# A change to a kernel

A Trainium2 kernel in raw Bass. Each change is traced through the code before it is run; then its result is given, and at the end why.

## The inputs

The reference program's inputs, by name, type and shape:

~~~text
L0_attn_a_x: float32 [32, 256, 128]
L0_attn_a_Wq: float32 [128, 128]
L0_attn_a_Wk: float32 [128, 128]
L0_attn_a_Wq2: float32 [128, 128]
L0_attn_a_Wk2: float32 [128, 128]
L0_attn_a_Wv: float32 [128, 128]
L0_attn_a_Wproj: float32 [128, 128]
L0_attn_b_W_charge: float32 [1, 128]
L0_attn_b_b_charge: float32 [1]
L0_attn_b_W_shell: float32 [64, 128]
L0_attn_b_b_shell: float32 [64]
L0_attn_b_omega: float32 [32, 64]
L0_attn_b_rff_bias: float32 [32]
L0_attn_b_W_combine: float32 [64, 320]
L0_attn_b_W_v: float32 [128, 128]
L0_attn_b_b_v: float32 [128]
L0_attn_b_W_out: float32 [128, 128]
L0_attn_b_b_out: float32 [128]
L0_attn_b_log_temp: float32 []
L0_ffn_centroids: float32 [8, 128]
L0_ffn_ln_g: float32 [128]
L0_ffn_ln_b: float32 [128]
L0_ffn_w1: float32 [8, 128, 512]
L0_ffn_b1: float32 [8, 512]
L0_ffn_w2: float32 [8, 512, 128]
L0_ffn_b2: float32 [8, 128]
~~~

## The kernel

This version passes the check below. Parts that the changes do not touch are left out, as marked.

~~~python
import math
from contextlib import ExitStack
import concourse.bass as bass
from concourse import mybir
F32 = mybir.dt.float32
BF16 = mybir.dt.bfloat16
I32 = mybir.dt.int32
U32 = mybir.dt.uint32
U16 = mybir.dt.uint16
ALU = mybir.AluOpType
ACT = mybir.ActivationFunctionType
AX = mybir.AxisListType
P = 128
D = 128
B, T = 32, 256
TOKENS = B * T
# ... lines 17 to 20 left out
E = 8
CAP = TOKENS // E
F = 512
FC = F // P
SLOTS = CAP // P
# ... lines 26 to 32 left out
CANDS = 15
# ... lines 34 to 40 left out
def wait_apart(eng, semaphore, value, passed):
    eng.wait_ge(semaphore, value)
    eng.sem_inc(passed, 1)
# ... lines 44 to 58 left out
def build(nc, d):
    with ExitStack() as whole:
        def keep(name, shape, dt=F32):
            return whole.enter_context(nc.sbuf_tensor(name, shape, dt))
        k = {
# ... lines 64 to 68 left out
            "high_key": keep("high_key", [P, E, TILES], U16),
            "low_key": keep("low_key", [P, E, TILES], U16),
# ... lines 71 to 77 left out
            "place": keep("place", [P, 2 * SLOTS, TILES], BF16),
            "eighth": keep("eighth", [P, 2 * SLOTS, TILES], BF16),
# ... lines 80 to 98 left out
        k["scores"] = keep("scores", [P, E, TILES])
        norm_rows = nc.dram_tensor("norm_rows", (TOKENS, WIDTH), F32, kind="Internal").ap()
        ffn_rows = nc.dram_tensor("ffn_rows", (TOKENS, D), F32, kind="Internal").ap()
        b2_parts = nc.dram_tensor("b2_parts", (3, E * D), BF16, kind="Internal").ap()
        phase(nc, attention_a, d, k)
        phase(nc, normalise_for_experts, d, k, norm_rows, 0)
        phase(nc, experts, d, k, norm_rows, ffn_rows, b2_parts, 0)
        phase(nc, attention_b, d, k, ffn_rows)
# ... lines 107 to 110 left out
def load_constants(sp, d, k, cent_cleared):
# ... lines 112 to 114 left out
    sp.dma_start(k["cent"][:, 0:E], d["centroids_t"]).then_inc(k["norm_consts"], 16)
    for name in ("digits", "weight", "before", "lanes", "place", "eighth"):
        sp.dma_start(k[name][:], d["c_" + name]).then_inc(k["consts"], 16)
    def wide(name, n):
        return d[name].rearrange("(a b) -> a b", a=1).broadcast_to([P, n])
    w_all, b_all = k["w_all"], k["b_all"]
    for dst, src in ((w_all[:, 0:SHELL], d["w_shell_t"]), (w_all[:, SHELL:SHELL + 1], d["w_charge_t"]),
# ... lines 122 to 126 left out
                     (k["temp"][:], d["L0_attn_b_log_temp"].broadcast_to([P, 1])), (k["decay"][:], d["c_decay"]),
# ... lines 128 to 130 left out
def attention_a(nc, sem, d, k):
# ... lines 132 to 135 left out
    GROUPS = [(0, 1, 0), (1, 1, 0), (0, 1, 1), (1, 1, 1), (0, 0, 0), (0, 0, 1)]
    LAG = 3
    DIAGONAL = [n for n, (keys, queries, half) in enumerate(GROUPS) if keys == queries]
# ... lines 139 to 143 left out
    with ExitStack() as ctx:
# ... lines 145 to 222 left out
        def at(n, count=1):
            return slice(n, n + count) if isinstance(n, int) else bass.ds(n, count)
        def later(g):
            return not isinstance(g, int) or g > 0
        with nc.Block() as block:
# ... lines 228 to 236 left out
            def _(pool):
# ... lines 238 to 246 left out
                def mask(g, n):
                    for b in range(2):
                        pool.wait_ge(patt_done, 2 * (STEPS * g + n) + b + 1)
                        pool.tensor_tensor(patt[n % LAG][:, b, :, :], patt[n % LAG][:, b, :, :], causal[:, None, :].broadcast_to([P, 4, P]),
# ... lines 251 to 356 left out
            def _(dve):
# ... lines 358 to 388 left out
                def rotate(g, t):
# ... lines 390 to 393 left out
                    dve.tensor_tensor(straight[:, t, :, :], src, rope[:, t, 0, None, :].broadcast_to([P, 4 * H, DH]),
                                      ALU.mult).then_inc(terms_done, 1)
                    for a in range(2):
                        here, there = slice(a * DH // 2, (a + 1) * DH // 2), slice((1 - a) * DH // 2, (2 - a) * DH // 2)
                        dve.tensor_tensor(crossed[:, t, :, there], src[:, :, here], rope[:, t, 1, None, here].broadcast_to([P, 4 * H, DH // 2]),
# ... lines 399 to 441 left out
            def _(pe):
                pe.wait_ge(ident_loaded, 16)
                pe.wait_ge(qk_loaded, 16 * 5)
                def turn_xn(g):
# ... lines 446 to 450 left out
                    for t in range(PER):
                        mm = pe.transpose(p_misc[:, t * P:(t + 1) * P], xn[:, t, :], k["ident"][:])
                    mm.then_inc(xt_done, 1)
                def projection(g, t):
# ... lines 455 to 459 left out
                    for c in range(4):
                        mm = pe.matmul(p_turn[32 * c:32 * c + 32, :], xn_t[:, t * P + 32 * c:t * P + 32 * c + 32],
                                       w_qk[:].rearrange("p s q n e -> p (s q n e)"), start=True, stop=True)
                    mm.then_inc(proj_done, 1)
                def values(g):
# ... lines 465 to 467 left out
                    for t in range(PER):
                        for c in range(4):
                            mm = pe.matmul(p_misc[32 * c:32 * c + 32, T + t * P:T + (t + 1) * P],
                                           xn_t[:, t * P + 32 * c:t * P + 32 * c + 32], w_v[:], start=True, stop=True)
                    mm.then_inc(v_done, 1)
                def turn_side(g, side):
# ... lines 474 to 476 left out
                    for half in range(HALVES):
                        for t in range(PER):
                            at_col = (half * PER + t) * P
                            mm = pe.transpose(p_turn[:, at_col:at_col + P], roped[:, t, side, half, :], k["ident"][:])
                    mm.then_inc(turned, 1)
                def scores(g, par, n):
                    keys, queries, half = GROUPS[n]
# ... lines 484 to 489 left out
                    for kind in range(KINDS):
                        for b in range(2):
# ... lines 492 to 495 left out
                            pe.matmul(out[:], k_t[par][rows, half, keys * P:(keys + 1) * P],
                                      q_t[par][rows, half, :, queries * P:(queries + 1) * P],
                                      start=True, stop=True).then_inc(second_done if kind else first_done, 1)
                def z(g, par, n):
                    keys, queries, half = GROUPS[n]
# ... lines 501 to 508 left out
                    for b in range(2):
                        for c in range(4):
                            h = 4 * (2 * half + b) + c
                            begins = n in (0, 4) and b == 0
                            ends = n in (3, 5) and b == 1
                            mm = pe.matmul(p_z[32 * c:32 * c + 32, queries * P:(queries + 1) * P], v[par][:, keys, 32 * h:32 * h + 32],
                                           patt[n % LAG][:, b, c, :], start=begins, stop=ends)
                    mm.then_inc(z_done, 1)
                def output(g):
                    pe.wait_ge(z_copied, g + 1)
                    pe.wait_ge(v_copied, PER * min(g + 3, B) if isinstance(g, int) else PER * g + 3 * PER)
                    for t in range(PER):
                        for c in range(4):
                            mm = pe.matmul(p_misc[32 * c:32 * c + 32, t * P:(t + 1) * P], z_t[:, t * P + 32 * c:t * P + 32 * c + 32],
                                           w_proj[:], start=True, stop=True)
                    mm.then_inc(y_done, 1)
# ... lines 525 to 565 left out
def normalise_for_experts(nc, sem, d, k, norm_rows, layer):
    tag = f"n{layer}"
    steps = TILES // GROUP
    NB = 4
    with ExitStack() as ctx:
# ... lines 571 to 618 left out
        def at(n, count=1):
            return slice(n, n + count) if isinstance(n, int) else bass.ds(n, count)
        with nc.Block() as block:
# ... lines 622 to 654 left out
            def _(dve):
# ... lines 656 to 682 left out
                def place(g, par):
                    dve.wait_ge(scores_turned, g + 3)
                    dve.tensor_scalar(scores[:, :, at(GROUP * g, GROUP)], p_sct[par][:, 0:P].rearrange("p (j e) -> p e j", j=GROUP)[:, 0:E, :],
# ... lines 686 to 701 left out
            def _(pe):
                pe.wait_ge(k["norm_consts"], 16 * 3)
                def turn_rows(g, b):
                    pe.wait_ge(norm_done, GROUP * g + GROUP)
                    pe.wait_ge(copied, g + 1)
                    for j in range(GROUP):
                        mm = pe.transpose(p_t[b % 2][:, j * P:(j + 1) * P], norm[b % NB][:, j, 0:D], k["ident"][:])
                    mm.then_inc(turned, 1)
# ... lines 710 to 715 left out
                def turn(g, b, i):
# ... lines 717 to 720 left out
                    for j in range(GROUP):
                        mm = pe.matmul(p_sc[b % 2][32 * j:32 * j + 32, 0:P], k["cent"][:], norm_t[b % 2][:, j, :], start=True, stop=True)
                    mm.then_inc(scored, 1)
# ... lines 724 to 751 left out
def experts(nc, sem, d, k, norm_rows, ffn_rows, b2_parts, layer):
    tag = f"e{layer}"
    per = TILES // CHUNKS
    SPAN = TILES // 8
# ... lines 756 to 758 left out
    with ExitStack() as ctx:
# ... lines 760 to 763 left out
        digits, weight, before = k["digits"], k["weight"], k["before"]
        lanes, place, eighth, consts = k["lanes"], k["place"], k["eighth"], k["consts"]
        ones = sb("ones", [P, P], BF16)
# ... lines 767 to 779 left out
        high_limit = sb("high_limit", [P, 1])
        low_limit = sb("low_limit", [P, 1])
        higher = sb("higher", [P, TILES], BF16)
        level = sb("level", [P, TILES], BF16)
        above = sb("above", [P, TILES], BF16)
        equal = sb("equal", [P, TILES], BF16)
        sure = sb("sure", [P, 1])
        rank = sb("rank", [P, TILES])
        within = sb("within", [P, TILES])
        chosen = [sb(f"chosen{i}", [P, TILES], BF16) for i in range(2)]
        order = sb("order", [P, TILES])
        slot = sb("slot", [P, TILES])
        rounded = sb("rounded", [P, TILES])
        low_b = sb("low_b", [P, TILES], BF16)
        high_b = sb("high_b", [P, TILES], BF16)
        lane_of = sb("lane_of", [P, CHUNKS, LOW, per], BF16)
        sixteenth = sb("sixteenth", [P, HIGH, TILES], BF16)
        tile_is = sb("tile_is", [P, HIGH, TILES], BF16)
        tile_of = sb("tile_of", [P, 2, HIGH, TILES], BF16)
        quarters = sb("quarters", [P, LOW])
        fold = sb("fold", [P, 2, 2, SLOTS])
        tok_hi = sb("tok_hi", [P, SLOTS])
        flip = sb("flip", [P, E - 1, TILES], I32)
        key = sb("key", [P, E - 1, TILES], I32)
        index = [sb(f"index{i}", [P, SLOTS], U32) for i in range(4)]
        w1 = [sb(f"w1_{i}", [P, F]) for i in range(2)]
        w2 = [sb(f"w2_{i}", [P, FC, D]) for i in range(2)]
        b1 = [sb(f"b1_{i}", [P, FC]) for i in range(2)]
        b2_raw = sb("b2_raw", [P, E])
        b2_split = sb("b2_split", [P, 3, E], BF16)
        b2_left = [sb(f"b2_left{i}", [P, E]) for i in range(2)]
        b2_rows = sb("b2_rows", [3, E, D], BF16)
        rows = [sb(f"rows{i}", [P, SLOTS, WIDTH]) for i in range(2)]
        rows_t = sb("rows_t", [P, CAP])
        hid = sb("hid", [P, FC, CAP])
        yb = [sb(f"yb{i}", [P, SLOTS, D]) for i in range(2)]
        p_cnt = ps("p_cnt")
        p_rank = ps("p_rank")
        p_list = ps("p_list")
# ... lines 819 to 824 stand in the diff
        b2_loaded = sem(f"b2_loaded_{tag}")
        b2_step = sem(f"b2_step_{tag}")
        b2_stored = sem(f"b2_stored_{tag}")
        b2_back = sem(f"b2_back_{tag}")
        wl = [sem(f"expert_loaded{i}_{tag}") for i in range(2)]
        reached = sem(f"reached_{tag}")
        counted = sem(f"counted_{tag}")
        sv = sem(f"search_step_{tag}")
        lv = sem(f"list_step_{tag}")
        marked = sem(f"marked_{tag}")
        ranked = sem(f"ranked_{tag}")
        chosen_done = sem(f"chosen_{tag}")
        chosen_ranked = sem(f"chosen_ranked_{tag}")
        lanes_done = sem(f"lanes_done_{tag}")
        tiles_done = sem(f"tiles_done_{tag}")
        parts_done = sem(f"parts_done_{tag}")
        parts_copied = sem(f"parts_copied_{tag}")
        listed = sem(f"listed_{tag}")
        index_done = sem(f"index_done_{tag}")
        gathered = [[sem(f"gathered_{h}_{i}_{tag}") for i in range(2)] for h in range(2)]
        rt_done = sem(f"rows_turned_{tag}")
        rt_copied = sem(f"rows_t_copied_{tag}")
        up_done = sem(f"up_done_{tag}")
        gelu_done = sem(f"gelu_done_{tag}")
        down_done = sem(f"down_done_{tag}")
        y_copied = sem(f"y_copied_{tag}")
        scattered = [sem(f"scattered{i}_{tag}") for i in range(2)]
        wait_passed = sem(f"passed_{tag}")
        keyed = sem(f"keyed_{tag}")
        set_late = sem(f"set_late_{tag}")
        def plan(eng, turn):
            for e in range(E + 2):
                turn(e, e % 2, e // 2)
        def does(e):
            if not isinstance(e, int):
                return True, (e - 1,), True
            lists = () if e == 0 or e > E - 1 else (e - 1,) if e < E - 1 else (e - 1, e)
            return e < E - 1, lists, e >= 2
        def list_of(l, par):
            return index[l % 4]
# ... lines 865 to 870 left out
        with nc.Block() as block:
            @block.sync
            def _(sp):
                def turn(e, par, half):
                    if isinstance(e, int) and e >= E:
                        return
                    at = bass.ds(e, 1) if not isinstance(e, int) else slice(e, e + 1)
                    w1_src = d["L0_ffn_w1"][at, :, :].rearrange("a p f -> (a p) f")
                    w2_src = d["L0_ffn_w2"][at, :, :].rearrange("a (p c) n -> (a p) c n", c=FC)
                    b1_src = d["L0_ffn_b1"][at, :].rearrange("a (p c) -> (a p) c", c=FC)
                    if not isinstance(e, int) or e > 1:
                        sp.wait_ge(y_copied, 2 * e - 2)
                    sp.dma_start(w1[par][:], w1_src).then_inc(wl[par], 16)
                    sp.dma_start(w2[par][:], w2_src).then_inc(wl[par], 16)
                    sp.dma_start(b1[par][:], b1_src).then_inc(wl[par], 16)
                if layer == 0:
                    sp.dma_start(b2_raw[:], d["L0_ffn_b2"].rearrange("e (a j) -> (e a) j", j=E)).then_inc(b2_loaded, 16)
                    sp.wait_ge(b2_step, SPLITS)
                    for part in range(3):
                        sp.dma_start(b2_parts[part, :].rearrange("(a j) -> a j", j=E), b2_split[:, part, :]).then_inc(b2_stored, 16)
                    sp.wait_ge(b2_stored, 16 * 3)
                sp.dma_start(b2_rows[:], b2_parts.rearrange("a (e n) -> a e n", n=D)).then_inc(b2_back, 16)
                plan(sp, turn)
            @block.vector
            def _(dve):
                dve.wait_ge(consts, 16 * 6)
                dve.memset(ones[:], 1.0).then_inc(sv, 1)
                dve.memset(avail[:], 1.0).then_inc(sv, 1)
                dve.tensor_copy(first_cand[:], digits[:, HALF, :, None].broadcast_to([P, CANDS, WIDE])).then_inc(sv, 1)
                dve.memset(count[:, 0:1], float(CAP)).then_inc(sv, 1)
                dve.memset(worth[:, 0, 0:1], 0.0).then_inc(sv, 1)
                dve.tensor_copy(worth[:, :, 1:], weight[:, HALF:PASSES, None].broadcast_to([P, HALF, CANDS])).then_inc(sv, 1)
                late_link = Chain(dve, set_late)
                key_link = Chain(dve, keyed)
                others = k["scores"][:, 1:E, :].bitcast(I32)
                def fold_half(half):
                    dve.tensor_reduce(fold[:, half, :, :], k["ident"][:].rearrange("p (c k h s) -> p h k s c", c=4, k=2, h=2)[:, half, :, :, :],
                                      AX.X, ALU.add).then_inc(set_late, 1)
                def sets_late():
                    return [[lambda: late_link(dve.tensor_copy(table[:], digits[:, HALF:PASSES, :, None].broadcast_to([P, HALF, CANDS, WIDE])))],
# ... lines 911 to 915 left out
                            [lambda: key_link(dve.tensor_copy(k["high_key"][:, 1:E, :], flip[:])),
                             lambda: late_link(dve.tensor_scalar(sixteenth[:, 0:SLOTS, :], eighth[:, 0:SLOTS, :], float(LOW), None, ALU.mult))],
                            [lambda: key_link(dve.tensor_scalar(flip[:], key[:], 0xffff, None, ALU.bitwise_and)),
                             lambda: late_link(dve.tensor_scalar(sixteenth[:, SLOTS:HIGH, :], eighth[:, 0:SLOTS, :], float(LOW), float(LOW * SLOTS),
                                                                 ALU.mult, ALU.add))],
                            [lambda: key_link(dve.tensor_copy(k["low_key"][:, 1:E, :], flip[:]))],
                            [lambda: fold_half(0), lambda: fold_half(1)]]
                dve.wait_ge(sv, SETUP)
                def listing(l, par):
# ... lines 925 to 937 left out
                    def tiles_are():
                        link(dve.tensor_tensor(tile_is[:], high_b[:, None, :].broadcast_to([P, HIGH, TILES]), sixteenth[:],
                                               ALU.is_equal))
                    def tiles():
                        if not isinstance(l, int) or l > 0:
                            dve.wait_ge(listed, l)
                        for kind in range(2):
                            dve.tensor_tensor(tile_of[:, kind, :, :], tile_is[:], place[:, kind * SLOTS, None, :].broadcast_to([P, HIGH, TILES]),
                                              ALU.mult).then_inc(tiles_done, 1)
                    def lane_chunk(c):
                        if c == 0 and (not isinstance(l, int) or l > 0):
                            dve.wait_ge(listed, l)
                        for n in (2 * c, 2 * c + 1):
                            dve.tensor_tensor(lane_of[:, n, :, :], low_b[:, None, n * per:(n + 1) * per].broadcast_to([P, LOW, per]),
                                              lanes[:, 0:LOW, :], ALU.is_equal).then_inc(lanes_done, 1)
                    def copy_parts():
                        dve.wait_ge(parts_done, l + 1)
                        dve.tensor_copy(quarters[:], p_part).then_inc(parts_copied, 1)
                    def result():
                        dve.wait_ge(listed, l + 1)
                        if l >= 4:
                            dve.wait_ge(scattered[l % 2], 16 * SLOTS * (l // 2 - 1))
                        dve.tensor_scalar(tok_hi[:], p_idx[:, 0:SLOTS], float(P), None, ALU.mult).then_inc(index_done, 1)
                        dve.wait_ge(index_done, 2 * l + 1)
                        dve.tensor_tensor(list_of(l, par)[:], tok_hi[:], p_idx[:, SLOTS:2 * SLOTS], ALU.add).then_inc(index_done, 1)
                        assert done[0] == LIST_LINKS, done
                    return slots, parts, tiles_are, tiles, lane_chunk, copy_parts, result
                def turn(e, par, half):
                    seek, lists, _ = does(e)
                    done = [0]
                    def link(ins):
                        done[0] += 1
                        ins.then_inc(sv, 1)
                        dve.wait_ge(sv, SETUP + SEARCH_LINKS * e + done[0])
                    def note(ins):
                        done[0] += 1
                        ins.then_inc(sv, 1)
                    def add_back(c, h):
                        dve.wait_ge(down_done, 2 * c + h + 1)
# ... lines 977 to 986 stand in the diff
                        dve.tensor_scalar(chosen[par][:], avail[:], 0.0, None, ALU.is_gt).then_inc(chosen_done, 1)
                        for l in lists:
                            if l != lists[0]:
                                add_back(e - 3, 1)
                            slots, parts, tiles_are, tiles, lane_chunk, copy_parts, result = listing(l, l % 2)
                            slots(), parts()
                            if l == lists[0]:
                                add_back(e - 3, 0)
                            tiles_are(), tiles()
                            for c in range(CHUNKS // 2):
                                lane_chunk(c)
                            copy_parts(), result()
                        return
                    windows = [[] for _ in range(PASSES)] if e else sets_late()
                    if lists:
                        slots, parts, tiles_are, tiles, lane_chunk, copy_parts, result = listing(lists[0], 1 - par)
                        chunks = [lambda c=c: lane_chunk(c) for c in range(CHUNKS // 2)]
                        windows = [[slots, parts], [tiles_are, chunks[0]], [tiles], chunks[1:3], [chunks[3]], [copy_parts], [result], []]
                    if e >= 3:
                        windows[0].insert(0, lambda: add_back(e - 3, 0))
                        windows[2].append(lambda: add_back(e - 3, 1))
                    low_key = k["low_key"][:, at, :].rearrange("p a n -> p (a n)")
                    link(dve.tensor_tensor(high_of[:], k["high_key"][:, at, :].rearrange("p a n -> p (a n)"), avail[:], ALU.mult))
                    for n in range(PASSES):
                        j, low = n % HALF, n >= HALF
                        c = (cand if j else first_cand)[:, :, None, :].broadcast_to([P, CANDS, TILES // 2 // WIDE, WIDE])
                        keys = low_of if low else high_of
                        for part in range(2):
                            mine = keys[:, part * TILES // 2:(part + 1) * TILES // 2].rearrange("p (a n w) -> p a n w", a=1, w=WIDE)
                            dve.tensor_tensor(reach[:, part, :, :].rearrange("p c (n w) -> p c n w", w=WIDE),
                                              mine.broadcast_to([P, CANDS, TILES // 2 // WIDE, WIDE]), c, ALU.is_ge).then_inc(reached, 1)
                        if n == HALF:
                            note(dve.tensor_scalar(level[:], high_of[:], high_limit[:, 0:1], None, ALU.is_equal))
                        for piece in windows[n]:
                            piece()
                        dve.wait_ge(counted, PASSES * e + n + 1)
                        link(dve.tensor_reduce(count[:, 1:], p_cnt[:, 0:SPAN * CANDS].rearrange("p (c n) -> p c n", c=CANDS), AX.X, ALU.add))
                        reached_to = worth[:, j + 1, 0:1] if j + 1 < HALF else (low_limit if low else high_limit)[:]
# ... lines 1025 to 1030 left out
                            link(dve.scalar_tensor_tensor(level_key[:], high_of[:], high_limit[:, 0:1], low_key, ALU.is_equal, ALU.mult))
                            link(dve.scalar_tensor_tensor(low_of[:], higher[:], 65535.0, level_key[:], ALU.mult, ALU.add))
                    dve.scalar_tensor_tensor(equal[:], low_key, low_limit[:, 0:1], level[:], ALU.is_equal, ALU.mult).then_inc(marked, 1)
                    link(dve.scalar_tensor_tensor(above[:], low_of[:], low_limit[:, 0:1], higher[:], ALU.is_gt, ALU.max,
                                                  accum_out=sure[:]))
                    assert done[0] == MARK_LINKS, done
                    dve.wait_ge(ranked, e + 1)
                    link(dve.tensor_tensor_scan(rank[:], ones_f[:, 0:TILES], p_rank[:, 0:TILES], 0.0, ALU.mult, ALU.add))
                    link(dve.scalar_tensor_tensor(within[:], rank[:], float(CAP), equal[:], ALU.is_lt, ALU.mult))
                    dve.tensor_tensor(chosen[par][:], within[:], above[:], ALU.add).then_inc(chosen_done, 1)
                    dve.wait_ge(chosen_done, e + 1)
                    link(dve.tensor_tensor(avail[:], avail[:], chosen[par][:], ALU.subtract))
                    assert done[0] == SEARCH_LINKS, done
                plan(dve, turn)
            @block.tensor
            def _(pe):
                pe.wait_ge(consts, 16 * 6)
                pe.wait_ge(sv, SETUP)
                def turn(e, par, half):
                    seek, lists, compute = does(e)
                    c = e - 2
                    rest = compute and (not isinstance(e, int) or c > 0)
                    def turn_rows(h):
                        if h == 0:
                            pe.wait_ge(wl[par], 48 * half)
                        pe.wait_ge(gathered[h][par], 16 * SLOTS // 2 * half)
                        if not isinstance(e, int) or c > 0 or h > 0:
                            pe.wait_ge(rt_copied, 2 * c + h)
                        for j in range(4):
                            mm = pe.transpose(p_t[:, j * P:(j + 1) * P], rows[par][:, 4 * h + j, 0:D], k["ident"][:])
                        mm.then_inc(rt_done, 1)
                    def up(m):
                        f, h = m % FC, m // FC
                        pe.wait_ge(rt_copied, 2 * c + h + 1)
                        if m >= 2:
                            pe.wait_ge(gelu_done, 8 * c + m - 1)
                        pe.matmul(p_h[m % 2][:], w1[par][:, f:F:FC], rows_t[:, h * 512:(h + 1) * 512],
                                  start=True, stop=True).then_inc(up_done, 1)
                    def down(t, c=c, par=par):
# ... lines 1070 to 1083 stand in the diff
                        if n == 0:
                            pe.wait_ge(tiles_done, 2 * l + 2)
                        for j in range(2 * per):
                            t = 2 * n * per + j
                            c = j % 4
                            mm = pe.matmul(p_part[32 * c:32 * c + 32, :], tile_of[:, :, :, t].rearrange("p k h -> p (k h)"),
                                           lane_of[:, t // per, :, t % per], start=(t < 4), stop=(t >= TILES - 4))
                        if n == CHUNKS // 2 - 1:
                            mm.then_inc(parts_done, 1)
                    def list_fold(l):
                        pe.wait_ge(parts_copied, l + 1)
                        for half in range(2):
                            mm = pe.matmul(p_idx[64 * half:64 * half + 64, :], quarters[:], fold[:, half, :, :].rearrange("p k s -> p (k s)"),
                                           start=True, stop=True)
                        mm.then_inc(listed, 1)
                    def rank_chosen(l, lpar):
                        pe.wait_ge(chosen_done, l + 1)
                        if not isinstance(l, int) or l > 0:
                            pe.wait_ge(index_done, 2 * l)
                        pe.matmul(p_list[:, 0:TILES], ones[:], chosen[lpar][:], start=True, stop=False)
                        pe.matmul(p_list[:, 0:TILES], before[:], chosen[lpar][:], start=False, stop=False)
                        pe.matmul(p_list[:, 1:TILES], minus_before[:], chosen[lpar][:, 0:TILES - 1], start=False, stop=True).then_inc(chosen_ranked, 1)
                    pieces = [[] for _ in range(PASSES + 2)]
                    turned = [lambda h=h: turn_rows(h) for h in range(2)] if compute else []
                    ups = [lambda m=m: up(m) for m in range(8)] if compute else []
                    downs = [lambda t=t: down(t) for t in range(SLOTS)] if compute else []
                    late = [lambda t=t: down(t, c - 1, 1 - par) for t in range(5, SLOTS)] if rest else []
                    if compute:
                        pieces = [turned[0:1] + late, ups[0:2] + turned[1:2] + ups[2:3], ups[3:6], ups[6:7], ups[7:8], downs[0:1],
                                  downs[1:2], downs[2:3], downs[3:4], downs[4:5]]
                    if isinstance(e, int) and e >= E:
                        pieces[0] = late[0:1] + turned[0:1] + late[1:2] + turned[1:2] + late[2:3]
                        pieces[1] = ups[0:3]
                    if isinstance(e, int) and e == E + 1:
                        pieces.append(downs[5:8])
                    if not seek:
                        for n, piece in enumerate(sum(pieces, [])):
# ... lines 1121 to 1134 stand in the diff
                    if lists:
                        l = lists[0]
                        for n, chunks in ((3, (0, 1, 2)), (4, (3,))):
                            pieces[n] = pieces[n] + [lambda q=q: list_chunk(l, q) for q in chunks]
                        pieces[5] = [lambda: list_fold(l)] + pieces[5]
                    for n in range(PASSES):
                        for q in range(TILES // SPAN):
                            if q % 4 == 0:
                                pe.wait_ge(reached, 2 * PASSES * e + 2 * n + q // 4 + 1)
                            mm = pe.matmul(p_cnt[:, 0:SPAN * CANDS], ones[:],
                                           reach[:, q // 4, :, (q % 4) * SPAN:(q % 4 + 1) * SPAN],
                                           start=(q == 0), stop=(q == TILES // SPAN - 1))
                        mm.then_inc(counted, 1)
                        if not compute:
                            for _ in range(3):
                                pe.matmul(p_h[0][:], ones[:], lanes[:, 0:LOW, :].rearrange("p a n -> p (a n)"), start=True, stop=True)
                        for piece in pieces[n]:
                            piece()
                    if e == 0:
                        pe.wait_ge(set_late, LATE)
                    pe.wait_ge(marked, e + 1)
                    pe.matmul(p_rank[:, 0:TILES], ones[:], equal[:], start=True, stop=False)
                    pe.matmul(p_rank[:, 0:TILES], before[:], equal[:], start=False, stop=False)
                    pe.matmul(p_rank[:, 1:TILES], minus_before[:], equal[:, 0:TILES - 1], start=False, stop=False)
                    pe.wait_ge(sv, SETUP + SEARCH_LINKS * e + MARK_LINKS)
                    pe.matmul(p_rank[:, 0:1], ones_f[:], sure[:, 0:1], start=False, stop=True).then_inc(ranked, 1)
                    for piece in pieces[PASSES]:
                        piece()
                    rank_chosen(e, par)
                    for piece in pieces[PASSES + 1]:
                        piece()
                plan(pe, turn)
            @block.scalar
            def _(act):
                act.wait_ge(k["norm_consts"], 16 * 3)
                def turn(e, par, half):
                    _, _, compute = does(e)
                    if not compute:
# ... lines 1173 to 1181 left out
                    def gelu(m):
                        f, h = m % FC, m // FC
                        act.wait_ge(up_done, 8 * c + m + 1)
                        if later:
                            act.wait_ge(down_done, 2 * c)
                        act.wait_ge(wl[par], 48 * half)
                        act.activation(hid[:, f, h * 512:(h + 1) * 512], p_h[m % 2][:], ACT.Gelu_apprx_tanh,
                                       bias=b1[par][:, f:f + 1]).then_inc(gelu_done, 1)
                    def bring_back():
                        if c >= 2:
                            act.wait_ge(scattered[par], 16 * SLOTS * (c // 2))
                        for j in range(SLOTS):
                            act.activation(yb[par][:, j, :], rows[par][:, j, 0:D], ACT.Identity, bias=rows[par][:, j, D + 1:D + 2],
                                           scale=rows[par][:, j, D:D + 1]).then_inc(added_back, 1)
# ... lines 1196 to 1198 left out
                    copy_rows(1)
                    for m in range(2, 8):
                        gelu(m)
                    bring_back()
                plan(act, turn)
            @block.gpsimd
            def _(pool):
                pool.wait_ge(consts, 16 * 6)
                if layer == 0:
                    link = Chain(pool, b2_step)
                    pool.wait_ge(b2_loaded, 16)
                    link(pool.tensor_copy(b2_split[:, 0, :], b2_raw[:]))
                    link(pool.tensor_tensor(b2_left[0][:], b2_raw[:], b2_split[:, 0, :], ALU.subtract))
                    link(pool.tensor_copy(b2_split[:, 1, :], b2_left[0][:]))
                    link(pool.tensor_tensor(b2_left[1][:], b2_left[0][:], b2_split[:, 1, :], ALU.subtract))
                    link(pool.tensor_copy(b2_split[:, 2, :], b2_left[1][:]))
                def gather(l, lpar):
                    if not isinstance(l, int) or l > 1:
                        pool.wait_ge(rt_done, 2 * l - 2)
                        pool.wait_ge(added_back, SLOTS * (l - 1))
                    wait_apart(pool, index_done, 2 * l + 2, wait_passed)
                    for j in range(SLOTS):
                        pool.indirect_dma_start(rows[lpar][:, j, :], None, norm_rows,
                                                bass.IndirectOffsetOnAxis(ap=list_of(l, lpar)[:, j:j + 1], axis=0)).then_inc(gathered[j // 4][lpar], 16)
                def scatter(c, par, half, h):
                    part = slice(h * SLOTS // 2, (h + 1) * SLOTS // 2)
                    wait_apart(pool, y_copied, 2 * c + h + 1, wait_passed)
                    for j in range(part.start, part.stop):
                        pool.indirect_dma_start(ffn_rows, bass.IndirectOffsetOnAxis(ap=list_of(c, par)[:, j:j + 1], axis=0),
                                                yb[par][:, j, :], None).then_inc(scattered[par], 16)
                def turn(e, par, half):
                    _, lists, compute = does(e)
                    last = len(lists) > 1
                    if compute and (not isinstance(e, int) or e > 2):
                        for h in range(2):
                            scatter(e - 3, 1 - par, half, h)
                            if last:
                                gather(lists[h], lists[h] % 2)
# ... lines 1237 to 1244 stand in the diff
def attention_b(nc, sem, d, k, rows_dram):
    W = FEAT + D
    TURN = 2 * PI
    KC = 3
    steps = TILES // GROUP
    LOADS = (0, 4, 8) + tuple(range(16, TILES + 1, 8))
    EDGES = (0, 4, 8, 16, 32, 48, TILES)
    SHARES = len(EDGES) - 1
    EARLY = steps // 2
    PARTS = ((0, TILES // 2), (TILES // 2, 3 * TILES // 4), (3 * TILES // 4, TILES))
    HEAD = 3
    def share(tile):
        return next(q for q in range(SHARES) if tile < EDGES[q + 1])
    with ExitStack() as ctx:
        def sb(name, shape, dt=F32):
            return ctx.enter_context(nc.sbuf_tensor(f"{name}_ab", shape, dt))
        def ps(name):
            return ctx.enter_context(nc.psum_tensor(f"{name}_ab", [P, 512], F32))
        w_all, w_shell, omega_t, b_shell = k["w_all"], k["w_shell"], k["omega_t"], k["b_shell"]
        b_all, b_rff, temp, c_mag, decay = k["b_all"], k["b_rff"], k["temp"], k["c_mag"], k["decay"]
        w_comb, w_out, b_out, bar, ident_b = k["w_comb"], k["w_out"], k["b_out"], k["bar"], k["ident_b"]
        values = sb("values", [P, TILES, D])
        phases = sb("phases", [P, TILES, 2, RFF])
        powers = sb("powers", [P, TILES, NM])
        eps = sb("eps", [P, 1])
        warm = sb("warm", [P, 1])
        sums = sb("sums", [P, TILES, 2])
        gap = sb("gap", [P, TILES])
        gap2 = sb("gap2", [P, TILES])
        var = sb("var", [P, TILES])
        std = sb("std", [P, TILES])
        small = [sb(f"small{i}", [P, 1]) for i in range(6)]
        bv_wide = sb("bv_wide", [P, P])
        a = [sb(f"a{i}", [P, GROUP, D]) for i in range(2)]
        a_t = [sb(f"a_t{i}", [P, GROUP, P]) for i in range(2)]
        feat = sb("feat", [P, TILES, FEAT])
        sq = [sb(f"sq{i}", [P, GROUP, SHELL]) for i in range(2)]
        ss = sb("ss", [P, TILES])
# ... lines 1283 to 1301 left out
        p_o, p_y, p_pt, p_phi = ps("p_o"), ps("p_y"), ps("p_pt"), ps("p_phi")
        p_t, p_f, p_w = p_tp, [p_s, [p_o, p_y]], p_pt
# ... lines 1304 to 1370 left out
        def at(n, count=1):
            return slice(n, n + count) if isinstance(n, int) else bass.ds(n, count)
        with nc.Block() as block:
# ... lines 1374 to 1386 left out
            def _(pool):
# ... lines 1388 to 1400 left out
                def products(g, par):
                    pool.wait_ge(tpt_done, PER * (g + 1))
                    for t in range(PER):
                        tile = at(PER * g + t)
                        pool.tensor_tensor(tp[par][:, t, 0:NM * 2 * RFF].rearrange("p (m f) -> p m f", m=NM),
                                           phases[:, tile, :, :].rearrange("p a b c -> p a (b c)").broadcast_to([P, NM, 2 * RFF]),
                                           powers[:, tile, :].rearrange("p a m -> p m a").broadcast_to([P, NM, 2 * RFF]),
                                           ALU.mult).then_inc(tp_done, 1)
                def values_and_bias(g, par):
                    pool.wait_ge(o_done, g + 1)
                    pool.tensor_copy(v[par][:], values[:, at(PER * g, PER), :]).then_inc(v_done, 1)
                    pool.tensor_tensor(k["x"][:, at(PER * g, PER), :], k["x"][:, at(PER * g, PER), :],
                                       b_out[:, None, :].broadcast_to([P, PER, D]), ALU.add).then_inc(xb_done, 1)
# ... lines 1414 to 1431 left out
            def _(pe):
# ... lines 1433 to 1438 left out
                def turn_rows(g):
# ... lines 1440 to 1442 left out
                    for j in range(GROUP):
                        mm = pe.transpose(p_t[g % 2][:, j * P:(j + 1) * P], a[g % 2][:, j, :], k["ident"][:])
                    mm.then_inc(turned, 1)
                turn_rows(0)
                for g in range(steps):
# ... lines 1448 to 1452 left out
                    for j in range(GROUP):
                        mm = pe.matmul(p_f[g % 2][j // 2][:, (j % 2) * 256:(j % 2) * 256 + W], a_t[g % 2][:, j, :], w_all[:],
                                       start=True, stop=True)
                        if j % 2:
                            mm.then_inc(made, 1)
                def turn_products(g, par):
                    for t in range(PER):
                        pe.wait_ge(tp_done, PER * g + t + 1)
                        pe.wait_ge(tpt_copied, ROOM + PER * g)
                        for c in range(KC):
                            mm = pe.transpose(p_tp[t][:, c * P:(c + 1) * P], tp[par][:, t, c * P:(c + 1) * P], k["ident"][:])
                        mm.then_inc(tpt_done, 1)
                def combine(g, par):
                    pe.wait_ge(tpt_copied, ROOM + PER * g + PER)
                    pe.wait_ge(phi_copied, ROOM + g)
                    for c in range(KC):
                        mm = pe.matmul(p_phi[:, 0:T], w_comb[:, c, :], tp_t[par][:, c, :], start=(c == 0), stop=(c == KC - 1))
                    mm.then_inc(phi_done, 1)
# ... lines 1471 to 1478 left out
                def turn_probs(g, par):
                    pe.wait_ge(e_done, 2 * g + 2)
                    pe.wait_ge(pt_copied, ROOM + g)
                    for c in range(3):
                        mm = pe.transpose(p_pt[:, c * P:(c + 1) * P], prob[par][:, c * P:(c + 1) * P], k["ident"][:])
                    mm.then_inc(pt_done, 1)
# ... lines 1485 to 1490 left out
                def output(g, par):
                    pe.wait_ge(o_copied, ROOM + g + 1)
                    pe.wait_ge(x_done, 2 * PER + 2 * g)
                    for t in range(PER):
                        mm = pe.matmul(p_y[:, t * D:(t + 1) * D], o_t[par][:, t * P:(t + 1) * P], w_out[:], start=True, stop=True)
                    mm.then_inc(y_done, 1)
# ... lines 1497 to 1516 left out
            def _(act):
# ... lines 1518 to 1535 left out
                def keep_values(g):
                    for half in range(2):
                        act.wait_ge(feat_done, 2 * g + half + 1)
                        part = slice(GROUP * g + 2 * half, GROUP * g + 2 * half + 2)
                        act.activation(values[:, part, :], p_f[g % 2][half][:, :].rearrange("p (t w) -> p t w", t=2)[:, :, FEAT:W],
# ... lines 1541 to 1623 left out
            def _(dve):
# ... lines 1625 to 1627 left out
                dve.tensor_copy(bv_wide[:], k["b_v"][:].broadcast_to([P, P])).then_inc(widened, 1)
# ... lines 1629 to 1666 left out
                def keep_features(g):
                    for half in range(2):
                        dve.wait_ge(made, 2 * g + half + 1)
                        part = slice(GROUP * g + 2 * half, GROUP * g + 2 * half + 2)
                        dve.tensor_tensor(feat[:, part, :], p_f[g % 2][half][:, :].rearrange("p (t w) -> p t w", t=2)[:, :, 0:FEAT],
                                          b_all[:, None, :].broadcast_to([P, 2, FEAT]), ALU.add).then_inc(feat_done, 1)
# ... lines 1673 to 1682 left out
                def angle_steps(n):
# ... lines 1684 to 1686 left out
                    def scaled():
                        dve.tensor_tensor(proj[:, part, :], feat[:, part, SHELL + 1:FEAT],
                                          ss[:, part, None].broadcast_to([P, size, RFF]), ALU.mult).then_inc(step, 1)
                    def offset():
                        dve.wait_ge(step, 1)
                        dve.tensor_tensor(proj[:, part, :], proj[:, part, :], b_rff[:, None, :].broadcast_to([P, size, RFF]),
# ... lines 1693 to 1704 left out
                def raise_charges(side):
# ... lines 1706 to 1712 left out
                    dve.tensor_tensor(powers[:, part, :], powers[:, part, :], c_mag[:, None, :].broadcast_to([P, TILES // 2, NM]),
# ... lines 1714 to 1755 left out
                def add(g, par):
# ... lines 1757 to 1761 left out
                    for t in range(PER):
                        xs = k["x"][:, at(PER * g + t), :].rearrange("p a e -> p (a e)")
                        dve.scalar_tensor_tensor(xs, p_y[:, t * D:(t + 1) * D], rmass[par][:, t:t + 1], xs,
# ... lines 1765 to 1799 left out
def _constants():
# ... lines 1801 to 1817 left out
    c["c_lanes"] = np.broadcast_to(p[None, :, None], (P, P, 8)).astype(bfloat16)
    place = np.zeros((P, 2, SLOTS, TILES), np.float32)
    place[:, 0] = np.arange(TILES)
    place[:, 1] = p[:, None, None]
    c["c_place"] = place.reshape(P, 2 * SLOTS, TILES).astype(bfloat16)
    c["c_eighth"] = np.broadcast_to(np.tile(np.arange(SLOTS), 2)[None, :, None], (P, 2 * SLOTS, TILES)).astype(bfloat16)
# ... lines 1824 to 1849 left out
~~~

## The check

Each version is built for the chip and then run in the instruction-level simulator with its race detector on. The run must end, and the outputs must be finite and agree with the reference within bounds. A version can fail by a data race, a semaphore race, a deadlock, NaN or inf, wrong values, a read of memory that it has not written, or a refusal by the build. The simulator fills memory that was never written with NaN and refuses most reads of bytes that still belong to an earlier tile.

## Change 1, to the kernel above

~~~diff
--- before.py
+++ after.py
@@ -819,6 +819,7 @@
         p_t = ps("p_t")
         p_h = [ps(f"p_h{i}") for i in range(2)]
         p_y = [ps(f"p_y{i}") for i in range(2)]
+        p_last = [p_y[0], p_cnt, p_y[1], p_rank]
         p_part = p_list[:, 2 * TILES:2 * TILES + LOW]
         p_idx = p_list[:, 2 * TILES + LOW:2 * TILES + LOW + 2 * SLOTS]
         added_back = sem(f"rows_back_{tag}")
@@ -977,10 +978,18 @@
                         dve.wait_ge(added_back, SLOTS * c + 4 * h + 4)
                         half_rows = yb[c % 2][:, 4 * h:4 * h + 4, :]
                         dve.tensor_tensor(half_rows, half_rows, p_y[h][:, :].rearrange("p (t n) -> p t n", n=D), ALU.add).then_inc(y_copied, 1)
+                    def add_back_pair(c, q):
+                        dve.wait_ge(down_done, 2 * c + q + 1)
+                        dve.wait_ge(added_back, SLOTS * c + 2 * q + 2)
+                        pair_rows = yb[c % 2][:, 2 * q:2 * q + 2, :]
+                        pair_y = p_last[q][:, 0:2 * D]
+                        dve.tensor_tensor(pair_rows, pair_rows, pair_y.rearrange("p (t n) -> p t n", n=D), ALU.add).then_inc(y_copied, 1)
                     if isinstance(e, int) and e >= E:
-                        for c in (e - 3, e - 2) if e == E + 1 else (e - 3,):
-                            add_back(c, 0)
-                            add_back(c, 1)
+                        add_back(e - 3, 0)
+                        add_back(e - 3, 1)
+                        if e == E + 1:
+                            for q in range(4):
+                                add_back_pair(e - 2, q)
                         return
                     at = bass.ds(e, 1) if not isinstance(e, int) else slice(e, e + 1)
                     if not seek:
@@ -1070,14 +1079,17 @@
                         pe.wait_ge(gelu_done, 8 * c + (4 if t < 4 else 8))
                         if t % 4 == 0 and (not isinstance(c, int) or c > 0):
                             pe.wait_ge(y_copied, 2 * c - 1 + t // 4)
-                        if t % 4 == 0:
+                        group = 2 if c == E - 1 else 4
+                        bank = p_last[t // 2] if c == E - 1 else p_y[t // 4]
+                        if t % group == 0:
                             if c == 0 and t == 0:
                                 pe.wait_ge(b2_back, 16)
-                            pe.matmul(p_y[t // 4][:, :], ones[0:3, :], b2_rows[:, c, None, :].broadcast_to([3, 4, D]), start=True, stop=False)
+                            pe.matmul(bank[:, 0:group * D], ones[0:3, :],
+                                      b2_rows[:, c, None, :].broadcast_to([3, group, D]), start=True, stop=False)
                         for f in range(FC):
-                            mm = pe.matmul(p_y[t // 4][:, (t % 4) * D:(t % 4 + 1) * D], hid[:, f, t * P:(t + 1) * P], w2[par][:, f, :],
-                                           start=False, stop=(t % 4 == 3 and f == FC - 1))
-                        if t % 4 == 3:
+                            mm = pe.matmul(bank[:, (t % group) * D:(t % group + 1) * D], hid[:, f, t * P:(t + 1) * P], w2[par][:, f, :],
+                                           start=False, stop=(t % group == group - 1 and f == FC - 1))
+                        if t % group == group - 1:
                             mm.then_inc(down_done, 1)
                     def list_chunk(l, n):
                         pe.wait_ge(lanes_done, CHUNKS * l + 2 * n + 2)
@@ -1121,14 +1133,14 @@
                             if lists and n == 6:
                                 for q in range(CHUNKS // 2):
                                     list_chunk(E - 2, q)
-                            if lists and n == 7:
+                            if lists and n == 8:
                                 list_fold(E - 2)
-                            if lists and n == 8:
+                            if lists and n == 9:
                                 rank_chosen(E - 1, (E - 1) % 2)
-                            if lists and n == 13:
+                            if lists and n == 15:
                                 for q in range(CHUNKS // 2):
                                     list_chunk(E - 1, q)
-                            if lists and n == 15:
+                            if lists and n == 17:
                                 list_fold(E - 1)
                             piece()
                         return
@@ -1237,8 +1249,11 @@
                     if lists and not last:
                         gather(lists[0], 1 - par)
                     if isinstance(e, int) and e == E + 1:
-                        for h in range(2):
-                            scatter(e - 2, par, half, h)
+                        for q in range(4):
+                            wait_apart(pool, y_copied, 2 * (e - 2) + q + 1, wait_passed)
+                            for j in (2 * q, 2 * q + 1):
+                                pool.indirect_dma_start(ffn_rows, bass.IndirectOffsetOnAxis(ap=list_of(e - 2, par)[:, j:j + 1], axis=0),
+                                                        yb[par][:, j, :], None).then_inc(scattered[par], 16)
                 plan(pool, turn)
                 for par in range(2):
                     pool.wait_ge(scattered[par], 16 * SLOTS * (E // 2))
~~~

### Trace

1. The hunks in order.
 - A list `p_last = [p_y[0], p_cnt, p_y[1], p_rank]`; it allocates nothing.
 - DVE gains `add_back_pair`: `down_done`, `added_back`, `y_copied`, `yb`, the four banks. The branch for e >= E is rewritten.
 - PE `down`: bank, width, start/stop flags and the `down_done` count for c == E-1.
 - PE's turn without a search: the positions 7, 8, 13, 15 become 8, 9, 15, 17.
 - Pool's last scatter: four pairs, waits on `y_copied`.

2. Which banks does the last expert write? c = 7 arises only at e = 9, since c = e-2. `late` uses c-1, so at e = 9 it runs down(5..7, 6) with group 4 on p_y[1]. For c = 7, group = 2 and bank = p_last[t // 2]: t=0,1 p_y[0]; t=2,3 p_cnt; t=4,5 p_y[1]; t=6,7 p_rank. The bias matmul comes at t=0,2,4,6, over columns 0:256, with `start=True`. Its moving operand is [3, 2, 128], 256 columns, matching the output. The four FC matmuls then write 0:128 or 128:256 with `start=False`. By the Trainium skill's PSUM page, a first_mm clears the bank's bits and sets those of its written columns, so both halves accumulate onto the bias. No other group starts in the bank between t and t+1. The stop falls at t%2 == 1 and f == FC-1. Values hold.

3. Counts of `down_done`. Experts 0 to 6 give two each, 14 in all. Expert 7 gives 15, 16, 17, 18 after t=1,3,5,7. DVE waits `2 * c + q + 1` = 15, 16, 17, 18. ACT's `act.wait_ge(down_done, 2 * c)` asks at most 14, met by `late` of expert 6 in pieces[0], before ups. These numbers agree.

4. Counts of `y_copied`. At e = 8 DVE runs add_back(5,0) and (5,1), as before. At e = 9 it runs add_back(6,0) and (6,1), reaching 14, then the pairs reach 15 to 18. PE's waits for c = 7 are `2 * c - 1 + t // 4`: t=0 asks 13, which is add_back(6,0), the last reader of p_y[0]; t=4 asks 14, the last reader of p_y[1]. Pool waits 15+q for pair q. Sync's largest wait is 2*7-2 = 12. All increments come from DVE in order, so no wait can be met by a foreign increment.

5. Does anything order p_cnt's old reader before PE's write at t=2, which has no `y_copied` wait? p_cnt was last read by `link(dve.tensor_reduce(count[:, 1:], p_cnt...` at e = 6, final pass. That link precedes `assert done[0] == MARK_LINKS`. PE at e = 6 waits `pe.wait_ge(sv, SETUP + SEARCH_LINKS * e + MARK_LINKS)`, and every link of DVE waits for its own value before the next, so the count is complete only after the reduce. The read ended long before e = 9.

6. The same question for p_rank at t=6. Its last reader is the scan at e = 6. It is a link; `within` follows, then `chosen[par]` increments chosen_done to 7. PE's rank_chosen(6) waits `chosen_done, l + 1` = 7. The scan is complete there. In turns 7, 8 and 9 `seek` is false, so neither bank has another printed user.

7. Can PE and DVE meet in one bank during the tail? While DVE reads p_y[0] for q=0, PE writes p_cnt; q=1 reads p_cnt after 16, when PE has moved to p_y[1]; q=2 reads p_y[1] after 17; q=3 reads p_rank after 18. No bank is revisited. add_back(6,1) reads p_y[1] and PE's t=4 waits for 14. The completion increment sits on the last matmul, and the Trainium skill's page on TensorE states that matmuls complete in program order. The bank pairs are disjoint in time.

8. New DVE operands. pair_rows is [P,2,128] fp32 SBUF; `p_last[q][:, 0:2 * D]` rearranges to [P,2,128] with one PSUM input, which is legal. The `ps` lines are left out, but passing code uses p_y over 4*D; p_cnt and p_rank come from the same `ps` call. `added_back` wait: 56 + 2q + 2 = 58, 60, 62, 64; ACT increments once per j in order, so rows 2q and 2q+1 are written. The last value, 64, is the total of eight experts.

9. Pool. scatter(6, h) runs first on `1 - par` = 0, then the pairs use par = 1, j = 2q and 2q+1. Each reads rows whose DVE add is covered by 15+q, while DVE writes only later rows. Eight DMAs of 16 on scattered[1] reach 512 with experts 1, 3, 5; the closing wait `16 * SLOTS * (E // 2)` = 512 is met. `list_of(7, 1)` is index[3], as before.

10. The shifted positions act only at e = 7, c = 5, where lists = (6, 7). The flat list: 0 turned0; 1-3 late; 4 up0; 5 up1; 6 turned1; 7 up2; 8-10 up3-5; 11 up6; 12 up7; 13-17 down0-4. There are 18 pieces, so n = 17 exists and list_fold(7) is issued, just before down(4). Had the list been one shorter, `listed` would never reach 8; it is not.

11. Can the later positions close a cycle? PE n=6 chunks of list 6, n=8 fold(6), n=9 rank_chosen(7), which waits index_done 14. DVE result(6) needs listed 7 from n=8 and scattered[0] >= 256, experts 0 and 2, scattered earlier. Then DVE runs add_back(4,1), needing down_done 10 (late, n=1-3), and slots, fed by chosen_ranked at n=9. Pieces 13 and 14, down(0) and down(1), now precede chunks(7): down(0) needs y_copied 9, given by add_back(4,0) before list 6's tiles, and gelu_done 44, whose ACT waits ask up_done and down_done 10. The left-out ACT lines 1173 to 1181 cannot be inspected. down(2) and down(3) need the same 44. Then fold(7) needs parts_copied 8 from DVE, after chunks at n=15. down(4) needs y_copied 10, given before list 7's slots, and gelu_done 48, after up7. No wait of DVE on a later PE piece appears.

12. Pool at e = 7: gather(6) wants rt_done 10 and added_back 40; gather(7) wants rt_done 12 (n=6) and added_back 48. bring_back(5) waits scattered[1] >= 256, experts 1 and 3, already out. Nothing circular.

13. p_list's regions at the moved places: relative order chunk(6), fold(6), rank(7), chunk(7), fold(7) is kept. rank(7) overwrites after index_done 14, so p_idx has been read; chunk(7) waits lanes_done and tiles_done, which follow DVE's reads of the ranks in the linked listing; fold(7) waits parts_copied 8.

14. Weighing: counts, banks and positions all agree. The riskiest new access is the write of p_rank and p_cnt without a `y_copied` wait of their own; the `sv` wait and the `chosen_done` wait at e = 6 close it. What is left is the unseen ACT lines. The forecast is a pass.

Verdict before the run: it passes the check (chance of passing: 92 in 100).

### Result

The version passed the check. It also gave the right result on a Trainium2 chip.

## Why change 1 passed

A near version failed with a data race:

~~~text
PsumBankConflict: PSUM bank conflict (core 0): DVE READ(p_y0_e0) and the earlier PE WRITE(p_y0_e0) both use PSUM bank 6, partitions 0-31, and nothing orders them: the earlier instruction is PE instruction #4996 and engine DVE is only synchronized with PE instructions through #4987.
Prior Instruction I-6160 :  PE Matmult out=[dt.float32@p_y0_e0_set+384:[[512, 128], [1, 128]]] in=[dt.float32@w2_1_e0_set+384:[[512, 128], [1, 128]], dt.float32@hid_e0_set+3456:[[4096, 128], [1, 128]]] start_tensor_calc=False stop_tensor_calc=True tile_size=(128, 128) tile_position=(0, 0)  update:S[down_done_e0]++1
[cut]
~~~

From that version to this one:

~~~diff
--- before.py
+++ after.py
@@ -820,4 +820,5 @@
         p_h = [ps(f"p_h{i}") for i in range(2)]
         p_y = [ps(f"p_y{i}") for i in range(2)]
+        p_last = [p_y[0], p_cnt, p_y[1], p_rank]
         p_part = p_list[:, 2 * TILES:2 * TILES + LOW]
         p_idx = p_list[:, 2 * TILES + LOW:2 * TILES + LOW + 2 * SLOTS]
@@ -982,5 +983,5 @@
                         dve.wait_ge(added_back, SLOTS * c + 2 * q + 2)
                         pair_rows = yb[c % 2][:, 2 * q:2 * q + 2, :]
-                        pair_y = p_y[q // 2][:, (q % 2) * 2 * D:(q % 2 + 1) * 2 * D]
+                        pair_y = p_last[q][:, 0:2 * D]
                         dve.tensor_tensor(pair_rows, pair_rows, pair_y.rearrange("p (t n) -> p t n", n=D), ALU.add).then_inc(y_copied, 1)
                     if isinstance(e, int) and e >= E:
@@ -1080,11 +1081,12 @@
                             pe.wait_ge(y_copied, 2 * c - 1 + t // 4)
                         group = 2 if c == E - 1 else 4
+                        bank = p_last[t // 2] if c == E - 1 else p_y[t // 4]
                         if t % group == 0:
                             if c == 0 and t == 0:
                                 pe.wait_ge(b2_back, 16)
-                            pe.matmul(p_y[t // 4][:, (t % 4) * D:(t % 4 + group) * D], ones[0:3, :],
+                            pe.matmul(bank[:, 0:group * D], ones[0:3, :],
                                       b2_rows[:, c, None, :].broadcast_to([3, group, D]), start=True, stop=False)
                         for f in range(FC):
-                            mm = pe.matmul(p_y[t // 4][:, (t % 4) * D:(t % 4 + 1) * D], hid[:, f, t * P:(t + 1) * P], w2[par][:, f, :],
+                            mm = pe.matmul(bank[:, (t % group) * D:(t % group + 1) * D], hid[:, f, t * P:(t + 1) * P], w2[par][:, f, :],
                                            start=False, stop=(t % group == group - 1 and f == FC - 1))
                         if t % group == group - 1:
~~~

The riskiest place is the last expert's tail: for c = 7 PE raises `down_done` after every second tile, and DVE adds that pair back while PE goes on. The near version kept q = 0 and q = 1 both in `p_y[0]`, in different columns. DVE, released by 15 (t=1), read `p_y0_e0` while PE's t=2 and t=3 wrote the rest of that bank. The message names that DVE read and PE #4996, at `+384` with `update:S[down_done_e0]++1`: the t=3 write, with DVE synchronized only through #4987. One bias and eight tile matmuls are nine instructions, which fits 4987 to 4996.

The deciding rule, in the message and in the Trainium skill's PSUM page, is that two engines must be ordered per bank and quadrant; disjoint columns do not help. `p_last = [p_y[0], p_cnt, p_y[1], p_rank]`, used by both `bank` and `pair_y`, gives each pair its own bank.

The borrowed banks are free. The last count reduce is a linked step before PE's `sv` wait at e = 6. The last rank scan precedes the `chosen_done` 7 on which `rank_chosen` waits. The old readers of `p_y[0]` and `p_y[1]` are covered by the `y_copied` waits for 13 and 14.

The trace in hindsight. The forecast was right. Step 7 decided it, asking whether PE and DVE meet in one bank during the tail and pairing the reads with their `down_done` values, 16 to 18 there and 15 in step 3. Steps 5 and 6 closed the reuse of `p_cnt` and `p_rank`. Recounted: `down_done` 14 before expert 7, `added_back` 58 to 64, `scattered[1]` 512, 18 pieces at e = 7. Steps 8, 11 and 13 rested partly on left-out lines: the `ps` definition, the ACT waits and the start of `listing`. The result settles the doubt about the ACT lines, for the simulator and for the chip run.

To carry over. When a PSUM result is split so that one engine drains a part while TensorE still writes the next, check that the parts lie in different banks or different quadrants, not just different columns, and that each borrowed bank's last reader is ordered before the new write.
